# A change to a kernel

A Trainium2 kernel in raw Bass. Each change is traced through the code before it is run; then its result is given, and at the end why.

## The inputs

From the reference program:

~~~python
kernel_name = 'mk_recurrent_d1_jaxref_r4_8a3611'
~~~

The reference program's inputs, by name, type and shape:

~~~text
L0_attn_x: float32 [1, 4096, 256]
L0_attn_time_decay: float32 [256]
L0_attn_time_first: float32 [256]
L0_attn_time_mix_k: float32 [1, 1, 256]
L0_attn_time_mix_v: float32 [1, 1, 256]
L0_attn_time_mix_r: float32 [1, 1, 256]
L0_attn_Wk: float32 [256, 256]
L0_attn_Wv: float32 [256, 256]
L0_attn_Wr: float32 [256, 256]
L0_attn_Wo: float32 [256, 256]
L0_ffn_cn_w1: float32 [256, 256]
L0_ffn_cn_b1: float32 [256]
L0_ffn_cn_w2: float32 [256, 128]
L0_ffn_cn_b2: float32 [128]
L0_ffn_cn_w3: float32 [128, 64]
L0_ffn_cn_b3: float32 [64]
L0_ffn_cn_w4: float32 [64, 1]
L0_ffn_cn_b4: float32 [1]
L0_ffn_gc_w1: float32 [256, 128]
L0_ffn_gc_b1: float32 [128]
L0_ffn_gc_w2: float32 [128, 64]
L0_ffn_gc_b2: float32 [64]
L0_ffn_gc_w3: float32 [64, 1]
L0_ffn_gc_b3: float32 [1]
L0_ffn_adaptive_range: float32 [1]
~~~

## The kernel

This version passes the check below.

~~~python
from contextlib import ExitStack
import concourse.bass as bass
from concourse import mybir
F32 = mybir.dt.float32
ALU = mybir.AluOpType
ACT = mybir.ActivationFunctionType
AX_X = mybir.AxisListType.X
P = 128
EXP_LN_SET = "natural_log_exp_and_others"
LN_EPS = 1e-5
NEG_INF = -1e38
BASE_COUPLING = 0.1
CYCLES = 3
AHEAD = CYCLES
NET_LAG = (-AHEAD, 0, 1)
MIX_LAG = -1
WKV_LAG = 0
Y_LAG = 1
OUT_LAG = 2
TANH_RING = AHEAD + 1
DECAY, FIRST, MIX, CN_B1, CN_B2, CN_B3, CN_B4, GC_B1, GC_B2, GC_B3, RANGE, SIGN, NVEC = (
    0, 2, 4, 10, 12, 13, 14, 15, 16, 17, 18, 19, 20)
class Slot:
    def __init__(self, tiles, base, reg=None):
        self.tiles, self.base, self.reg = tiles, base, reg
    def live(self, lag):
        return 0 <= self.base - lag < self.tiles
    def count(self, lag, per_tile, k=0):
        const = per_tile * (self.base - lag) + k
        if self.reg is None:
            return max(0, min(const, per_tile * self.tiles))
        assert const > 0
        return self.reg * per_tile + const
    def round(self, chain, per_round, k=0):
        const = per_round * (self.base - max(NET_LAG[chain], 0) + 1) + k
        return const if self.reg is None else self.reg * per_round + const
    def tile(self, lag):
        return self.base - lag if self.reg is None else self.reg + (self.base - lag)
def rwkv_coupled_ffn(nc, x, vec, wk_t, wv_t, wr_t, wo_t, cn_w1, cn_w2, cn_w3, cn_w4, gc_w1, gc_w2, gc_w3, out):
    T, C = x.shape
    M = C // P
    TN = 512
    NT = T // TN
    SUB = TN // P
    D2 = cn_w2.shape[1]
    D3 = cn_w3.shape[1]
    SLOTS = NT + OUT_LAG
    LOOPS = ((OUT_LAG + 1, NT - AHEAD), (NT - AHEAD, NT + MIX_LAG))
    assert M == 2 and D2 == P and D3 == 64 and SUB * C == 2 * TN
    x_tiles = x.rearrange("(g s p) c -> g p s c", s=SUB, p=P)
    out_tiles = out.rearrange("(g s p) c -> g p s c", s=SUB, p=P)
    with ExitStack() as ctx:
        def sb(name, *shape):
            return ctx.enter_context(nc.sbuf_tensor(name, [P, *shape], F32))
        def sem(name):
            return ctx.enter_context(nc.semaphore(name))
        vecs = sb("vecs", NVEC)
        w_kvr = sb("w_kvr", 3, M, C)
        w_o = sb("w_o", M, C)
        w_c1 = sb("w_c1", M, C)
        w_c2 = sb("w_c2", M, D2)
        w_c3 = sb("w_c3", D3)
        w_c4 = sb("w_c4", P)
        w_g1 = sb("w_g1", M, D2)
        w_g2 = sb("w_g2", D3)
        w_g3 = sb("w_g3", P)
        ident = sb("ident", P)
        decay_pos = sb("decay_pos", M)
        decay = sb("decay", M)
        neg_first = sb("neg_first", M)
        half_b4 = sb("half_b4", 1)
        half_g3 = sb("half_g3", 1)
        beta = sb("beta", 1)
        alpha = sb("alpha", 1)
        range_sign = sb("range_sign", 1)
        base_sign = sb("base_sign", 1)
        stats = sb("stats", NT, SUB, 6)
        meanvar = sb("meanvar", NT, SUB, 2)
        var_eps = sb("var_eps", NT, SUB)
        power = sb("power", SUB)
        rstd = sb("rstd", NT, SUB)
        shift = sb("shift", NT, SUB)
        tile_sums = sb("tile_sums", M, NT)
        ctx_sum = sb("ctx_sum", M)
        ctx_mean = sb("ctx_mean", M)
        g_h1 = sb("g_h1", 1)
        g_h2 = sb("g_h2", 1)
        g_tanh = sb("g_tanh", 1)
        xt = sb("xt", M, 1 + T)
        diff = sb("diff", M, TN)
        mixed = sb("mixed", 3, M, TN)
        kv = sb("kv", 2, M, TN)
        r_tanh = sb("r_tanh", M, TN)
        rel = sb("rel", M, TN)
        ex = sb("ex", 4, M, TN)
        STATE_Y, TOKEN_Y, STATE_W, TOKEN_W = range(4)
        opq = sb("opq", 3, M, 1 + TN)
        b2v = sb("b2v", M, TN)
        den = sb("den", M, TN)
        num = sb("num", M, TN)
        rec = sb("rec", M, TN)
        y = sb("y", M, TN)
        num_r = sb("num_r", M, TN)
        h1 = [sb(f"h1_{c}", M, TN) for c in range(CYCLES)]
        h2 = [sb(f"h2_{c}", TN) for c in range(CYCLES)]
        h3 = [sb(f"h3_{c}", TN) for c in range(CYCLES)]
        tanh_0 = sb("tanh_0", TANH_RING, TN)
        tanh_c = [None] + [sb(f"tanh_{c}", TN) for c in range(1, CYCLES)]
        coup = [sb(f"coup_{c}", TN) for c in range(CYCLES)]
        turned = [b2v, sb("turned", M, TN)]
        state = [sb(f"state_{c}", M, TN) for c in range(CYCLES)]
        o_tanh = sb("o_tanh", SUB, C)
        gate = sb("gate", SUB, C)
        resid = sb("resid", SUB, C)
        XS = 4
        x_stage = ex[:, :, :, :].rearrange("p a m t -> p a (m t)").rearrange("p a (s c) -> p a s c", c=C)
        xn_stage = kv[:, :, :, :].rearrange("p a m t -> p a (m t)").rearrange("p a (s c) -> p a s c", c=C)
        ps = ctx.enter_context(nc.psum_tensor("ps", [P, 8, TN], F32))
        KVR_BANK = 2 * CYCLES
        GLOBAL_BANK = 2
        tok = ps[:, KVR_BANK:KVR_BANK + 2, :].rearrange("p b t -> p (b t)").rearrange("p (s c) -> p s c", c=C)
        s_vec = sem("vec_loaded")
        s_wc = sem("coupling_weights_loaded")
        s_wg = sem("global_weights_loaded")
        s_wt = sem("rwkv_weights_loaded")
        s_x = [sem(f"x_loaded_{i}") for i in range(XS)]
        s_zero = sem("ident_zeroed")
        s_ident = sem("ident_ready")
        s_init = sem("carries_ready")
        s_decay = sem("decay_ready")
        s_const = sem("constants_ready")
        s_power = sem("power_ready")
        s_stat = sem("stats_done")
        s_mv = sem("meanvar_done")
        s_ve = sem("variance_plus_eps_done")
        s_rstd = sem("rstd_done")
        s_shift = sem("shift_done")
        s_xn_v = sem("xn_vector_done")
        s_xn_s = sem("xn_scalar_done")
        s_xn_p = sem("xn_pool_done")
        s_xt = sem("xt_transposed")
        s_xe = sem("xt_stored")
        s_sum = sem("context_summed")
        s_mean = sem("context_mean_done")
        s_gp = sem("global_layer_done")
        s_ga = sem("global_act_done")
        s_alpha = sem("alpha_ready")
        s_diff = sem("diff_done")
        s_mix = sem("mix_done")
        s_kvr = sem("kvr_done")
        s_kv = sem("kv_stored")
        s_r = sem("r_stored")
        s_rt = sem("r_tanh_done")
        s_o = sem("o_scanned")
        s_rel = sem("rel_done")
        s_relu = sem("output_exponents_done")
        s_arg = sem("state_exponents_done")
        s_ex = sem("exps_done")
        s_b2v = sem("b2v_done")
        s_q = sem("q_scanned")
        s_p = sem("p_scanned")
        s_aq = sem("aq_done")
        s_ap = sem("ap_done")
        s_den = sem("den_done")
        s_bv = sem("bv_done")
        s_num = sem("num_done")
        s_numr = sem("num_times_r_done")
        s_carry = sem("carry_done")
        s_ln = sem("ln_done")
        s_rec = sem("rec_done")
        s_y = sem("y_done")
        s_h1 = [sem(f"h1_pre_{c}") for c in range(CYCLES)]
        s_h2 = [sem(f"h2_pre_{c}") for c in range(CYCLES)]
        s_h3 = [sem(f"h3_pre_{c}") for c in range(CYCLES)]
        s_lg = [sem(f"logit_{c}") for c in range(CYCLES)]
        s_g1 = [sem(f"h1_done_{c}") for c in range(CYCLES)]
        s_g2 = [sem(f"h2_done_{c}") for c in range(CYCLES)]
        s_g3 = [sem(f"h3_done_{c}") for c in range(CYCLES)]
        s_th = [sem(f"tanh_done_{c}") for c in range(CYCLES)]
        s_cs = [sem(f"coupling_done_{c}") for c in range(CYCLES)]
        s_mul = [sem(f"turn_done_{c}") for c in range(CYCLES)]
        s_st = [sem(f"state_done_{c}") for c in range(CYCLES)]
        s_tp = sem("out_transposed")
        s_ot = sem("o_tanh_done")
        s_gate = sem("gate_done")
        s_proj = sem("out_projected")
        s_z = sem("gated_done")
        s_xr = sem("residual_loaded")
        s_add = sem("sum_done")
        s_out = sem("out_stored")
        def last_round(chain, per_round, k):
            assert chain == 1
            return per_round * (NT + 1) + k
        def run_slots(eng, slot_body, drain=None):
            for j in range(LOOPS[0][0]):
                slot_body(Slot(NT, j))
            for first, end in LOOPS:
                with eng.Fori(0, end - first) as i:
                    slot_body(Slot(NT, first, i))
            if drain:
                drain(*(Slot(NT, j) for j in range(LOOPS[-1][1], SLOTS)))
            else:
                for j in range(LOOPS[-1][1], SLOTS):
                    slot_body(Slot(NT, j))
        def xt_cols(slot, lag, first=1):
            if slot.reg is None:
                at = (slot.base - lag) * TN + first
                return xt[:, :, at:at + TN]
            return xt[:, :, bass.ds(slot.reg * TN + ((slot.base - lag) * TN + first), TN)]
        def tanh_of(s, lag):
            if s.reg is None:
                return tanh_0[:, s.tile(lag) % TANH_RING, :]
            return tanh_0[:, :, :].rearrange("p r t -> p (r t)")[
                :, bass.ds((s.tile(lag) % TANH_RING) * TN, TN)]
        def turned_tile(s):
            if s.live(NET_LAG[0]):
                return tok
            return ps[:, 0:2, :].rearrange("p b t -> p (b t)").rearrange("p (s c) -> p s c", c=C)
        def prologue_cols(t):
            return xt[:, :, 1 + t * TN:1 + (t + 1) * TN]
        def source(slot, cycle, lag):
            return xt_cols(slot, lag) if cycle == 0 else state[cycle - 1][:, :, :]
        MIX_AFTER = 2
        PROLOGUE_NET = {1: [(0, 0)], 2: [(0, 1)], 3: [(0, 2)], 4: [(1, 0)], 5: [(1, 1)], 6: [(1, 2)],
                        7: [(2, 0), (2, 1), (2, 2)]}
        block = ctx.enter_context(nc.Block())
        @block.sync
        def _(sp):
            def rows(w):
                return w.rearrange("(k p) n -> p k n", p=P)
            def load_x(g):
                if g >= XS:
                    sp.wait_ge(s_xn_v, g - XS + 1)
                    sp.wait_ge(s_xn_s, 2 * (g - XS + 1))
                    sp.wait_ge(s_xn_p, g - XS + 1)
                sp.dma_start(x_stage[:, g % XS, :, :], x_tiles[g]).then_inc(s_x[g % XS], 16)
            def load_w(dst, src, loaded):
                sp.dma_start(dst, src).then_inc(loaded, 16)
            load_x(0)
            sp.dma_start(vecs[:, :], vec).then_inc(s_vec, 16)
            load_x(1)
            load_w(w_c1[:, :, :], rows(cn_w1), s_wc)
            load_x(2)
            load_w(w_c2[:, :, :], rows(cn_w2), s_wc)
            load_x(3)
            load_w(w_c3[:, :], cn_w3, s_wc)
            load_w(w_c4[0:D3, :], cn_w4, s_wc)
            load_x(4)
            load_w(w_g1[:, :, :], rows(gc_w1), s_wg)
            load_w(w_g2[:, :], gc_w2, s_wg)
            load_w(w_g3[0:D3, :], gc_w3, s_wg)
            load_x(5)
            for i, w in enumerate((wk_t, wv_t, wr_t)):
                load_w(w_kvr[:, i, :, :], rows(w), s_wt)
            load_x(6)
            load_w(w_o[:, :, :], rows(wo_t), s_wt)
            load_x(7)
            def slot_body(s):
                if s.live(OUT_LAG):
                    sp.wait_ge(s_out, s.count(OUT_LAG, 16))
                    sp.dma_start(resid[:, :, :], x_tiles[s.tile(OUT_LAG)]).then_inc(s_xr, 16)
                    if s.live(OUT_LAG - 1):
                        sp.wait_ge(s_add, s.count(OUT_LAG, 1, 1))
                        sp.dma_start(out_tiles[s.tile(OUT_LAG)], resid[:, :, :]).then_inc(s_out, 16)
                    else:
                        for h in range(2):
                            sp.wait_ge(s_add, NT + h)
                            sp.dma_start(out_tiles[NT - 1, :, 2 * h:2 * h + 2, :],
                                         resid[:, 2 * h:2 * h + 2, :]).then_inc(s_out, 16)
            run_slots(sp, slot_body)
            sp.wait_ge(s_out, 16 * (NT + 1))
        @block.gpsimd
        def _(pool):
            nc.gpsimd.memset(ident[:, :], 0.0).then_inc(s_zero, 1)
            pool.wait_ge(s_zero, 1)
            nc.gpsimd.affine_select(out=ident[:, :], in_=ident[:, :], compare_op=ALU.not_equal, fill=1.0,
                                    base=0, pattern=[[-1, P]], channel_multiplier=1).then_inc(s_ident, 1)
            nc.gpsimd.memset(xt[:, :, 0:1], 0.0).then_inc(s_init, 1)
            nc.gpsimd.memset(opq[:, 0, :, 0:1], NEG_INF).then_inc(s_init, 1)
            nc.gpsimd.memset(opq[:, 1:3, :, 0:1], 0.0).then_inc(s_init, 1)
            pool.wait_ge(s_init, 3)
            nc.gpsimd.memset(power[:, :], -0.5).then_inc(s_power, 1)
            pool.wait_ge(s_power, 1)
            def inverse_std(g):
                pool.wait_ge(s_mv, SUB * (g + 1))
                nc.gpsimd.tensor_scalar(var_eps[:, g, :], meanvar[:, g, :, 1], 1.0, LN_EPS, ALU.mult,
                                        ALU.add).then_inc(s_ve, 1)
                pool.wait_ge(s_ve, g + 1)
                nc.gpsimd.tensor_tensor(rstd[:, g, :], var_eps[:, g, :], power[:, :], ALU.pow).then_inc(s_rstd, 1)
            def difference(s):
                if s.live(MIX_LAG):
                    pool.wait_ge(s_mix, s.count(MIX_LAG, 3 * M))
                    nc.gpsimd.tensor_tensor(diff[:, :, :], xt_cols(s, MIX_LAG), xt_cols(s, MIX_LAG, 0),
                                            ALU.subtract).then_inc(s_diff, 1)
            inverse_std(0)
            for g in range(NT):
                if g + 1 < NT:
                    inverse_std(g + 1)
                pool.wait_ge(s_shift, g + 1)
                if g >= 2:
                    pool.wait_ge(s_xt, M * (g - 1))
                nc.gpsimd.tensor_scalar(xn_stage[:, g % 2, 1, :], x_stage[:, g % XS, 1, :], rstd[:, g, 1:2],
                                        shift[:, g, 1:2], ALU.mult, ALU.add).then_inc(s_xn_p, 1)
                if g == MIX_AFTER:
                    pool.wait_ge(s_xe, M)
                    difference(Slot(NT, MIX_LAG))
            pool.wait_ge(s_xe, M * NT)
            def slot_body(s):
                difference(s)
                if s.live(OUT_LAG) and s.live(OUT_LAG - 1):
                    pool.wait_ge(s_xr, s.count(OUT_LAG, 16, 16))
                    pool.wait_ge(s_z, s.count(OUT_LAG, 2, 2))
                    nc.gpsimd.tensor_tensor(resid[:, :, :], gate[:, :, :], resid[:, :, :],
                                            ALU.add).then_inc(s_add, 1)
            run_slots(pool, slot_body)
        @block.scalar
        def _(act):
            act.wait_ge(s_vec, 16)
            nc.scalar.activation(decay_pos[:, :], vecs[:, DECAY:DECAY + M], ACT.Exp).then_inc(s_decay, 1)
            act.wait_ge(s_const, 7)
            def gelu1(c, round_start):
                for m in range(M):
                    act.wait_ge(s_h1[c], round_start(c, M, m + 1))
                    nc.scalar.activation(h1[c][:, m, :], ps[:, 2 * c + m, :], ACT.Gelu,
                                         bias=vecs[:, CN_B1 + m:CN_B1 + m + 1]).then_inc(s_g1[c], 1)
            def gelu2(c, round_start):
                act.wait_ge(s_h2[c], round_start(c, 1, 1))
                nc.scalar.activation(h2[c][:, :], ps[:, 2 * c, :], ACT.Gelu,
                                     bias=vecs[:, CN_B2:CN_B2 + 1]).then_inc(s_g2[c], 1)
            def gelu3(c, round_start):
                act.wait_ge(s_h3[c], round_start(c, 1, 1))
                nc.scalar.activation(h3[c][0:D3, :], ps[0:D3, 2 * c + 1, :], ACT.Gelu,
                                     bias=vecs[0:D3, CN_B3:CN_B3 + 1]).then_inc(s_g3[c], 1)
            def tanh_logit(c, round_start, dst):
                act.wait_ge(s_lg[c], round_start(c, 1, 1))
                nc.scalar.activation(dst, ps[:, 2 * c, :], ACT.Tanh, scale=0.5,
                                     bias=half_b4[:, :]).then_inc(s_th[c], 1)
            def prologue_round(c, per_round, k):
                return k
            def normalise(g):
                act.wait_ge(s_shift, g + 1)
                if g >= 2:
                    act.wait_ge(s_xt, M * (g - 1))
                for k in range(SUB // 2, SUB):
                    nc.scalar.activation(xn_stage[:, g % 2, k, :], x_stage[:, g % XS, k, :], ACT.Identity,
                                         bias=shift[:, g, k:k + 1], scale=rstd[:, g, k:k + 1]
                                         ).then_inc(s_xn_s, 1)
            def store_xt(g):
                for m in range(M):
                    act.wait_ge(s_xt, M * g + m + 1)
                    nc.scalar.activation(xt[:, m, 1 + g * TN:1 + (g + 1) * TN], ps[:, KVR_BANK + m, :],
                                         ACT.Identity, accum_out=tile_sums[:, m, g:g + 1]).then_inc(s_xe, 1)
            nc.scalar.preload_act_table(ACT.Gelu)
            normalise(0)
            for g in range(NT):
                if g + 1 < NT:
                    normalise(g + 1)
                store_xt(g)
                for layer, t in PROLOGUE_NET.get(g, ()):
                    (gelu1, gelu2, gelu3)[layer](t, prologue_round)
            def store_k(s, m):
                act.wait_ge(s_kvr, s.count(WKV_LAG, 6, m + 1))
                act.wait_ge(s_rel, s.count(WKV_LAG, 1))
                nc.scalar.copy(kv[:, 0, m, :], ps[:, KVR_BANK + m, :]).then_inc(s_kv, 1)
            act.wait_ge(s_gp, 1)
            nc.scalar.activation(g_h1[:, :], ps[:, GLOBAL_BANK, 0:1], ACT.Gelu,
                                 bias=vecs[:, GC_B1:GC_B1 + 1]).then_inc(s_ga, 1)
            tanh_logit(0, prologue_round, tanh_0[:, 0, :])
            act.wait_ge(s_gp, 2)
            nc.scalar.activation(g_h2[0:D3, :], ps[0:D3, GLOBAL_BANK, 1:2], ACT.Gelu,
                                 bias=vecs[0:D3, GC_B2:GC_B2 + 1]).then_inc(s_ga, 1)
            tanh_logit(2, prologue_round, tanh_0[:, 2, :])
            act.wait_ge(s_gp, 3)
            nc.scalar.activation(g_tanh[:, :], ps[:, GLOBAL_BANK, 2:3], ACT.Tanh, scale=0.5,
                                 bias=half_g3[:, :]).then_inc(s_ga, 1)
            store_k(Slot(NT, 0), 0)
            store_k(Slot(NT, 0), 1)
            tanh_logit(1, prologue_round, tanh_0[:, 1, :])
            act.wait_ge(s_alpha, 2)
            for c in range(1, CYCLES):
                act.wait_ge(s_th[c], 1)
            def coupling(s, c):
                lag = max(NET_LAG[c], 0)
                if s.live(lag):
                    if c == 0:
                        act.wait_ge(s_th[0], max(1, s.base - AHEAD + 2) + (0 if s.reg is None else s.reg))
                        th = tanh_of(s, 0)
                    elif s.reg is None and s.tile(lag) == NT - 1 and c == 2:
                        act.wait_ge(s_th[1], last_round(1, 1, 1))
                        th = tanh_c[1][:, :]
                    else:
                        act.wait_ge(s_th[c], s.round(c, 1, 1))
                        th = tanh_c[c][:, :]
                    act.wait_ge(s_mul[c], s.count(lag, 1))
                    nc.scalar.activation(coup[c][:, :], th, ACT.Identity, scale=beta[:, :],
                                         bias=alpha[:, :]).then_inc(s_cs[c], 1)
            def store_v(s, m):
                if s.live(WKV_LAG):
                    act.wait_ge(s_kvr, s.count(WKV_LAG, 6, M + m + 1))
                    act.wait_ge(s_bv, s.count(WKV_LAG, 1))
                    nc.scalar.copy(kv[:, 1, m, :], ps[:, KVR_BANK + m, :]).then_inc(s_kv, 1)
            def log_den(s):
                if s.live(Y_LAG):
                    act.wait_ge(s_den, s.count(Y_LAG, 1, 1))
                    act.wait_ge(s_y, s.count(Y_LAG, 1))
                    nc.scalar.activation(rec[:, :, :], den[:, :, :], ACT.Ln).then_inc(s_ln, 1)
            def reciprocal(s):
                if s.live(Y_LAG):
                    act.wait_ge(s_ln, s.count(Y_LAG, 1, 1))
                    nc.scalar.activation(rec[:, :, :], rec[:, :, :], ACT.Exp, scale=-1.0).then_inc(s_rec, 1)
            def output_exponents(s):
                if s.live(WKV_LAG):
                    act.wait_ge(s_rel, s.count(WKV_LAG, 1, 1))
                    for m in range(M):
                        nc.scalar.activation(ex[:, STATE_Y, m, :], rel[:, m, :], ACT.Relu, scale=-1.0,
                                             bias=vecs[:, FIRST + m:FIRST + m + 1]).then_inc(s_relu, 1)
                        nc.scalar.activation(ex[:, TOKEN_Y, m, :], rel[:, m, :], ACT.Relu,
                                             bias=neg_first[:, m:m + 1]).then_inc(s_relu, 1)
            def store_r(s):
                if s.live(WKV_LAG):
                    for m in range(M):
                        act.wait_ge(s_kvr, s.count(WKV_LAG, 6, 2 * M + m + 1))
                        act.wait_ge(s_numr, s.count(WKV_LAG, 1))
                        nc.scalar.copy(r_tanh[:, m, :], ps[:, KVR_BANK + m, :]).then_inc(s_r, 1)
            def exponentials(s):
                if s.live(WKV_LAG):
                    for i, (kind, scale) in enumerate(((STATE_W, 1.0), (TOKEN_W, -1.0))):
                        act.wait_ge(s_arg, s.count(WKV_LAG, 2 * M, M * (i + 1)))
                        nc.scalar.activation(ex[:, kind, :, :], ex[:, kind, :, :], ACT.Exp,
                                             scale=scale).then_inc(s_ex, 1)
                    act.wait_ge(s_relu, s.count(WKV_LAG, 2 * M, 2 * M))
                    nc.scalar.activation(ex[:, 0:2, :, :], ex[:, 0:2, :, :], ACT.Exp, scale=-1.0).then_inc(s_ex, 1)
            def tanh_r(s):
                if s.live(WKV_LAG):
                    act.wait_ge(s_r, s.count(WKV_LAG, M, M))
                    nc.scalar.activation(r_tanh[:, :, :], r_tanh[:, :, :], ACT.Tanh, scale=0.5).then_inc(s_rt, 1)
            def tanh_out(s):
                if s.live(OUT_LAG):
                    for h in range(2):
                        act.wait_ge(s_tp, s.count(OUT_LAG, 2, h + 1))
                        act.wait_ge(s_gate, s.count(OUT_LAG, 2))
                        nc.scalar.activation(o_tanh[:, 2 * h:2 * h + 2, :], turned_tile(s)[:, 2 * h:2 * h + 2, :],
                                             ACT.Tanh, scale=0.5).then_inc(s_ot, 1)
            def exp_session(s):
                if s.live(WKV_LAG) or s.live(Y_LAG):
                    nc.scalar.preload_act_table_set(EXP_LN_SET)
                    log_den(s)
                    store_v(s, 0)
                    reciprocal(s)
                    store_v(s, 1)
                    output_exponents(s)
                    store_r(s)
                    exponentials(s)
                    nc.scalar.preload_act_table(ACT.Gelu)
            def slot_body(s):
                nets = [c for c in (2, 1, 0) if s.live(NET_LAG[c])]
                if s.base > 0:
                    for m in range(M):
                        store_k(s, m)
                coupling(s, 0)
                exp_session(s)
                tanh_r(s)
                for c in (2, 0):
                    if c in nets:
                        gelu1(c, s.round)
                tanh_out(s)
                if 1 in nets:
                    gelu1(1, s.round)
                for layer in (gelu2, gelu3):
                    for c in nets:
                        layer(c, s.round)
                for c in nets:
                    tanh_logit(c, s.round, tanh_of(s, NET_LAG[0]) if c == 0 else tanh_c[c][:, :])
                for c in (2, 1):
                    coupling(s, c)
            def drain(a, b, c):
                for m in range(M):
                    store_k(a, m)
                coupling(a, 0)
                exp_session(a)
                gelu1(1, a.round)
                gelu1(2, a.round)
                tanh_out(a)
                gelu2(1, a.round)
                tanh_r(a)
                gelu2(2, a.round)
                gelu3(1, a.round)
                tanh_logit(1, a.round, tanh_c[1][:, :])
                coupling(a, 1)
                gelu3(2, a.round)
                tanh_logit(2, a.round, tanh_c[2][:, :])
                coupling(a, 2)
                nc.scalar.preload_act_table_set(EXP_LN_SET)
                log_den(b)
                reciprocal(b)
                nc.scalar.preload_act_table(ACT.Gelu)
                gelu1(1, last_round)
                gelu2(1, last_round)
                tanh_out(b)
                gelu3(1, last_round)
                tanh_logit(1, last_round, tanh_c[1][:, :])
                coupling(b, 2)
                tanh_out(c)
            run_slots(act, slot_body, drain)
        @block.vector
        def _(dve):
            V = nc.vector
            dve.wait_ge(s_vec, 16)
            V.tensor_scalar(neg_first[:, :], vecs[:, FIRST:FIRST + M], -1.0, None, ALU.mult).then_inc(s_const, 1)
            V.tensor_scalar(half_b4[:, :], vecs[:, CN_B4:CN_B4 + 1], 0.5, None, ALU.mult).then_inc(s_const, 1)
            V.tensor_scalar(half_g3[:, :], vecs[:, GC_B3:GC_B3 + 1], 0.5, None, ALU.mult).then_inc(s_const, 1)
            V.tensor_tensor(range_sign[:, :], vecs[:, RANGE:RANGE + 1], vecs[:, SIGN:SIGN + 1],
                            ALU.mult).then_inc(s_const, 1)
            V.tensor_scalar(base_sign[:, :], vecs[:, SIGN:SIGN + 1], BASE_COUPLING, None,
                            ALU.mult).then_inc(s_const, 1)
            dve.wait_ge(s_const, 4)
            V.tensor_scalar(beta[:, :], range_sign[:, :], 0.3, None, ALU.mult).then_inc(s_const, 1)
            dve.wait_ge(s_decay, 1)
            V.tensor_scalar(decay[:, :], decay_pos[:, :], -1.0, None, ALU.mult).then_inc(s_const, 1)
            def tile_stats(g):
                dve.wait_ge(s_x[g % XS], 16 * (g // XS + 1))
                for k in range(SUB):
                    V.bn_stats(stats[:, g, k, :], x_stage[:, g % XS, k, :]).then_inc(s_stat, 1)
                for k in range(SUB):
                    dve.wait_ge(s_stat, SUB * g + k + 1)
                    V.bn_aggr(meanvar[:, g, k, :], stats[:, g, k, :]).then_inc(s_mv, 1)
            def tile_shift(g):
                dve.wait_ge(s_rstd, g + 1)
                V.scalar_tensor_tensor(out=shift[:, g, :], in0=meanvar[:, g, :, 0], scalar=-1.0,
                                       in1=rstd[:, g, :], op0=ALU.mult, op1=ALU.mult).then_inc(s_shift, 1)
            def mix(s):
                if s.live(MIX_LAG):
                    prev = xt_cols(s, MIX_LAG, 0)
                    dve.wait_ge(s_diff, s.count(MIX_LAG, 1, 1))
                    for w in range(3):
                        dve.wait_ge(s_kvr, max(0, s.count(MIX_LAG, 6, 2 * w - 4)) if s.reg is None else
                                    s.count(MIX_LAG, 6, 2 * w - 4))
                        for m in range(M):
                            V.scalar_tensor_tensor(out=mixed[:, w, m, :], in0=diff[:, m, :],
                                                   scalar=vecs[:, MIX + M * w + m:MIX + M * w + m + 1],
                                                   in1=prev[:, m, :], op0=ALU.mult, op1=ALU.add
                                                   ).then_inc(s_mix, 1)
            tile_stats(0)
            tile_stats(1)
            tile_shift(0)
            for g in range(NT):
                if g + 2 < NT:
                    tile_stats(g + 2)
                if g + 1 < NT:
                    tile_shift(g + 1)
                if g >= 2:
                    dve.wait_ge(s_xt, M * (g - 1))
                V.tensor_scalar(xn_stage[:, g % 2, 0, :], x_stage[:, g % XS, 0, :], meanvar[:, g, 0, 0:1],
                                rstd[:, g, 0:1], ALU.subtract, ALU.mult).then_inc(s_xn_v, 1)
                if g == MIX_AFTER:
                    mix(Slot(NT, MIX_LAG))
            dve.wait_ge(s_wt, 16 * 4)
            V.tensor_scalar(w_o[:, :, :], w_o[:, :, :], 0.25, None, ALU.mult).then_inc(s_const, 1)
            dve.wait_ge(s_xe, M * NT)
            V.tensor_reduce(ctx_sum[:, :], tile_sums[:, :, :], AX_X, ALU.add).then_inc(s_sum, 1)
            dve.wait_ge(s_sum, 1)
            V.tensor_scalar(ctx_mean[:, :], ctx_sum[:, :], 1.0 / T, None, ALU.mult).then_inc(s_mean, 1)
            dve.wait_ge(s_ga, 3)
            V.tensor_tensor(alpha[:, :], range_sign[:, :], g_tanh[:, :], ALU.mult).then_inc(s_alpha, 1)
            dve.wait_ge(s_alpha, 1)
            V.scalar_tensor_tensor(out=alpha[:, :], in0=alpha[:, :], scalar=0.7, in1=base_sign[:, :],
                                   op0=ALU.mult, op1=ALU.add).then_inc(s_alpha, 1)
            def update(s, c):
                lag = c
                if s.live(lag):
                    last = s.reg is None and s.tile(lag) == NT - 1
                    src = h1[0][:, :, :] if last and c == 2 else source(s, c, lag)
                    dst = h1[0] if last and c == 1 else state[c]
                    dve.wait_ge(s_cs[c], s.count(lag, 1, 1))
                    if c:
                        dve.wait_ge(s_st[c - 1], s.count(lag, M, M))
                    if c == 0 and s.live(OUT_LAG):
                        dve.wait_ge(s_st[2], s.count(OUT_LAG, M, M))
                    tu = turned[c % 2]
                    V.tensor_tensor(tu[:, :, :], coup[c][:, :].unsqueeze(1).to_broadcast([P, M, TN]), src,
                                    ALU.mult).then_inc(s_mul[c], 1)
                    dve.wait_ge(s_mul[c], s.count(lag, 1, 1))
                    if dst is h1[0]:
                        dve.wait_ge(s_h2[0], NT - AHEAD + 1)
                    elif c + 1 < CYCLES:
                        dve.wait_ge(s_h1[c + 1], s.count(lag, M, M))
                        if s.live(lag + 1):
                            dve.wait_ge(s_st[c + 1], s.count(lag + 1, M, M))
                    else:
                        dve.wait_ge(s_tp, s.count(lag, 2))
                    V.tensor_tensor(dst[:, 0, :], src[:, 0, :], tu[:, 1, :], ALU.add).then_inc(s_st[c], 1)
                    V.tensor_tensor(dst[:, 1, :], src[:, 1, :], tu[:, 0, :], ALU.subtract).then_inc(s_st[c], 1)
            O, PN, Q = 0, 1, 2
            def maxima(s):
                if s.live(WKV_LAG):
                    for m in range(M):
                        dve.wait_ge(s_kv, s.count(WKV_LAG, 2 * M, m + 1))
                        dve.wait_ge(s_carry, s.count(WKV_LAG, 1))
                        V.tensor_tensor_scan(opq[:, O, m, 1:1 + TN], decay[:, m:m + 1].to_broadcast([P, TN]),
                                             kv[:, 0, m, :], opq[:, O, m, 0:1], ALU.add, ALU.max).then_inc(s_o, 1)
            def exponents(s):
                if s.live(WKV_LAG):
                    dve.wait_ge(s_o, s.count(WKV_LAG, M, M))
                    dve.wait_ge(s_relu, s.count(WKV_LAG, 2 * M))
                    V.tensor_tensor(rel[:, :, :], opq[:, O, :, 0:TN], kv[:, 0, :, :],
                                    ALU.subtract).then_inc(s_rel, 1)
                    dve.wait_ge(s_rel, s.count(WKV_LAG, 1, 1))
                    for kind, op in ((STATE_W, ALU.min), (TOKEN_W, ALU.max)):
                        for m in range(M):
                            V.tensor_scalar(ex[:, kind, m, :], rel[:, m, :], decay[:, m:m + 1], 0.0, ALU.add,
                                            op).then_inc(s_arg, 1)
            def recurrences(s):
                if s.live(WKV_LAG):
                    dve.wait_ge(s_ex, s.count(WKV_LAG, 3, 2))
                    dve.wait_ge(s_st[0], s.count(0, M, M))
                    dve.wait_ge(s_kv, s.count(WKV_LAG, 2 * M, 2 * M))
                    V.tensor_tensor(b2v[:, :, :], ex[:, TOKEN_W, :, :], kv[:, 1, :, :], ALU.mult).then_inc(s_b2v, 1)
                    for m in range(M):
                        V.tensor_tensor_scan(opq[:, Q, m, 1:1 + TN], ex[:, STATE_W, m, :], ex[:, TOKEN_W, m, :],
                                             opq[:, Q, m, 0:1], ALU.mult, ALU.add).then_inc(s_q, 1)
                    dve.wait_ge(s_b2v, s.count(WKV_LAG, 1, 1))
                    for m in range(M):
                        V.tensor_tensor_scan(opq[:, PN, m, 1:1 + TN], ex[:, STATE_W, m, :], b2v[:, m, :],
                                             opq[:, PN, m, 0:1], ALU.mult, ALU.add).then_inc(s_p, 1)
            def gate_state(s):
                if s.live(OUT_LAG):
                    dve.wait_ge(s_add, s.count(OUT_LAG, 1))
                    for h in range(2):
                        dve.wait_ge(s_ot, s.count(OUT_LAG, 2, h + 1))
                        V.scalar_tensor_tensor(out=gate[:, 2 * h:2 * h + 2, :], in0=o_tanh[:, 2 * h:2 * h + 2, :],
                                               scalar=1.0, in1=turned_tile(s)[:, 2 * h:2 * h + 2, :], op0=ALU.add,
                                               op1=ALU.mult).then_inc(s_gate, 1)
            def denominator(s):
                if s.live(WKV_LAG):
                    dve.wait_ge(s_ex, s.count(WKV_LAG, 3, 3))
                    dve.wait_ge(s_q, s.count(WKV_LAG, M, M))
                    dve.wait_ge(s_ln, s.count(WKV_LAG, 1))
                    V.tensor_tensor(den[:, :, :], ex[:, STATE_Y, :, :], opq[:, Q, :, 0:TN],
                                    ALU.mult).then_inc(s_aq, 1)
                    dve.wait_ge(s_p, s.count(WKV_LAG, M, M))
                    dve.wait_ge(s_numr, s.count(WKV_LAG, 1))
                    V.tensor_tensor(num[:, :, :], ex[:, STATE_Y, :, :], opq[:, PN, :, 0:TN],
                                    ALU.mult).then_inc(s_ap, 1)
                    dve.wait_ge(s_aq, s.count(WKV_LAG, 1, 1))
                    V.tensor_tensor(den[:, :, :], ex[:, TOKEN_Y, :, :], den[:, :, :], ALU.add).then_inc(s_den, 1)
            def numerator(s):
                if s.live(WKV_LAG):
                    V.tensor_tensor(b2v[:, :, :], ex[:, TOKEN_Y, :, :], kv[:, 1, :, :], ALU.mult).then_inc(s_bv, 1)
                    dve.wait_ge(s_ap, s.count(WKV_LAG, 1, 1))
                    V.tensor_copy(opq[:, :, :, 0:1], opq[:, :, :, TN:TN + 1]).then_inc(s_carry, 1)
                    dve.wait_ge(s_bv, s.count(WKV_LAG, 1, 1))
                    V.tensor_tensor(num[:, :, :], num[:, :, :], b2v[:, :, :], ALU.add).then_inc(s_num, 1)
            def wkv_output(s):
                if s.live(Y_LAG):
                    dve.wait_ge(s_rec, s.count(Y_LAG, 1, 1))
                    dve.wait_ge(s_numr, s.count(Y_LAG, 1, 1))
                    dve.wait_ge(s_proj, s.count(Y_LAG, 2))
                    V.tensor_tensor(y[:, :, :], num_r[:, :, :], rec[:, :, :], ALU.mult).then_inc(s_y, 1)
            def times_r(s):
                if s.live(WKV_LAG):
                    dve.wait_ge(s_num, s.count(WKV_LAG, 1, 1))
                    dve.wait_ge(s_rt, s.count(WKV_LAG, 1, 1))
                    if s.live(Y_LAG):
                        dve.wait_ge(s_y, s.count(Y_LAG, 1, 1))
                    V.scalar_tensor_tensor(out=num_r[:, :, :], in0=r_tanh[:, :, :], scalar=1.0, in1=num[:, :, :],
                                           op0=ALU.add, op1=ALU.mult).then_inc(s_numr, 1)
            def gated(s, h):
                if s.live(OUT_LAG):
                    dve.wait_ge(s_gate, s.count(OUT_LAG, 2, h + 1))
                    dve.wait_ge(s_proj, s.count(OUT_LAG, 2, h + 1))
                    V.tensor_tensor(gate[:, 2 * h:2 * h + 2, :], tok[:, 2 * h:2 * h + 2, :],
                                    gate[:, 2 * h:2 * h + 2, :], ALU.mult).then_inc(s_z, 1)
            def slot_body(s):
                update(s, 2)
                update(s, 1)
                maxima(s)
                exponents(s)
                update(s, 0)
                mix(s)
                recurrences(s)
                gate_state(s)
                denominator(s)
                numerator(s)
                wkv_output(s)
                times_r(s)
                for h in range(2):
                    gated(s, h)
            def drain(a, b, c):
                update(a, 2)
                update(a, 1)
                maxima(a)
                exponents(a)
                update(a, 0)
                recurrences(a)
                gate_state(a)
                denominator(a)
                update(b, 1)
                numerator(a)
                wkv_output(a)
                times_r(a)
                for h in range(2):
                    gated(a, h)
                update(b, 2)
                gate_state(b)
                wkv_output(b)
                for h in range(2):
                    gated(b, h)
                update(c, 2)
                gate_state(c)
                dve.wait_ge(s_xr, 16 * NT)
                for h in range(2):
                    gated(c, h)
                    dve.wait_ge(s_z, 2 * (NT - 1) + h + 1)
                    V.tensor_tensor(resid[:, 2 * h:2 * h + 2, :], gate[:, 2 * h:2 * h + 2, :],
                                    resid[:, 2 * h:2 * h + 2, :], ALU.add).then_inc(s_add, 1)
            run_slots(dve, slot_body, drain)
        @block.tensor
        def _(pe):
            mm = nc.tensor.matmul
            pe.wait_ge(s_ident, 1)
            def layer1(c, round_start, src, ready=None):
                if ready:
                    pe.wait_ge(*ready)
                pe.wait_ge(s_th[c], round_start(c, 1, 0))
                for m in range(M):
                    for k in range(M):
                        last = mm(ps[:, 2 * c + m, :], w_c1[:, k, m * P:(m + 1) * P], src[:, k, :],
                                  start=(k == 0), stop=(k == M - 1))
                    last.then_inc(s_h1[c], 1)
            def layer2(c, round_start):
                pe.wait_ge(s_g1[c], round_start(c, M, M))
                for k in range(M):
                    last = mm(ps[:, 2 * c, :], w_c2[:, k, :], h1[c][:, k, :], start=(k == 0), stop=(k == M - 1))
                last.then_inc(s_h2[c], 1)
            def layer3(c, round_start):
                pe.wait_ge(s_g2[c], round_start(c, 1, 1))
                mm(ps[0:D3, 2 * c + 1, :], w_c3[:, :], h2[c][:, :], start=True, stop=True).then_inc(s_h3[c], 1)
            def logits(c, round_start):
                pe.wait_ge(s_g3[c], round_start(c, 1, 1))
                mm(ps[:, 2 * c, :], w_c4[0:D3, :], h3[c][0:D3, :], start=True, stop=True).then_inc(s_lg[c], 1)
            def prologue_round(c, per_round, k):
                return k
            def prologue_net(step):
                for layer, t in PROLOGUE_NET.get(step, ()):
                    if layer == 0:
                        layer1(t, prologue_round, prologue_cols(t), (s_xe, M * (t + 1)))
                    else:
                        (layer2, layer3)[layer - 1](t, prologue_round)
            for g in range(NT):
                pe.wait_ge(s_xn_v, g + 1)
                pe.wait_ge(s_xn_p, g + 1)
                pe.wait_ge(s_xn_s, 2 * (g + 1))
                for m in range(M):
                    if g >= 1:
                        pe.wait_ge(s_xe, M * (g - 1) + m + 1)
                    for k in range(SUB):
                        last = nc.tensor.transpose(ps[:, KVR_BANK + m, k * P:(k + 1) * P],
                                                   xn_stage[:, g % 2, k, m * P:(m + 1) * P], ident[:, :])
                    last.then_inc(s_xt, 1)
                if g == 0:
                    pe.wait_ge(s_wc, 16 * 4)
                prologue_net(g)
            def project(s, w, m):
                pe.wait_ge(s_mix, s.count(WKV_LAG, 3 * M, M * (w + 1)))
                if w == 0:
                    pe.wait_ge(s_z, s.count(OUT_LAG, 2))
                else:
                    pe.wait_ge(s_kv, s.count(WKV_LAG, 2 * M, M * (w - 1) + m + 1))
                for k in range(M):
                    last = mm(ps[:, KVR_BANK + m, :], w_kvr[:, w, k, m * P:(m + 1) * P],
                              mixed[:, w, k, :], start=(k == 0), stop=(k == M - 1))
                last.then_inc(s_kvr, 1)
            pe.wait_ge(s_wg, 16 * 3)
            pe.wait_ge(s_wt, 16 * 4)
            pe.wait_ge(s_xe, M * NT)
            logits(0, prologue_round)
            pe.wait_ge(s_mean, 1)
            for m in range(M):
                last = mm(ps[:, GLOBAL_BANK, 0:1], w_g1[:, m, :], ctx_mean[:, m:m + 1], start=(m == 0),
                          stop=(m == 1))
            last.then_inc(s_gp, 1)
            logits(2, prologue_round)
            pe.wait_ge(s_ga, 1)
            mm(ps[0:D3, GLOBAL_BANK, 1:2], w_g2[:, :], g_h1[:, :], start=True, stop=True).then_inc(s_gp, 1)
            project(Slot(NT, 0), 0, 0)
            pe.wait_ge(s_ga, 2)
            mm(ps[:, GLOBAL_BANK, 2:3], w_g3[0:D3, :], g_h2[0:D3, :], start=True, stop=True).then_inc(s_gp, 1)
            project(Slot(NT, 0), 0, 1)
            pe.wait_ge(s_ga, 3)
            logits(1, prologue_round)
            pe.wait_ge(s_const, 8)
            def turn_state(s):
                if s.live(OUT_LAG):
                    pe.wait_ge(s_st[2], s.count(OUT_LAG, M, M))
                    if not s.live(NET_LAG[0]):
                        pe.wait_ge(s_th[0], NT - AHEAD + 1)
                    for h in range(2):
                        if s.live(NET_LAG[0]):
                            pe.wait_ge(s_r, s.count(WKV_LAG, M, h + 1))
                            pe.wait_ge(s_z, s.count(OUT_LAG, 2))
                        pe.wait_ge(s_gate, s.count(OUT_LAG, 2))
                        for k in (2 * h, 2 * h + 1):
                            for m in range(M):
                                last = nc.tensor.transpose(turned_tile(s)[:, k, m * P:(m + 1) * P],
                                                           state[2][:, m, k * P:(k + 1) * P], ident[:, :])
                        last.then_inc(s_tp, 1)
            def project_out(s, h):
                if s.live(OUT_LAG):
                    pe.wait_ge(s_y, s.count(OUT_LAG, 1, 1))
                    if s.live(NET_LAG[0]):
                        pe.wait_ge(s_gate, s.count(OUT_LAG, 2, h + 1))
                    else:
                        pe.wait_ge(s_r, s.count(WKV_LAG, M, h + 1))
                        pe.wait_ge(s_z, s.count(OUT_LAG, 2))
                    for k in (2 * h, 2 * h + 1):
                        for m in range(M):
                            last = mm(tok[:, k, :], y[:, m, k * P:(k + 1) * P], w_o[:, m, :],
                                      start=(m == 0), stop=(m == M - 1))
                    last.then_inc(s_proj, 1)
            def slot_body(s):
                nets = [c for c in (2, 1, 0) if s.live(NET_LAG[c])]
                if s.live(WKV_LAG):
                    for w in range(3):
                        for m in range(M):
                            if s.base > 0 or w > 0:
                                project(s, w, m)
                if 2 in nets:
                    layer1(2, s.round, state[1], (s_st[1], s.count(1, M, M)))
                if 0 in nets:
                    layer1(0, s.round, xt_cols(s, NET_LAG[0]))
                turn_state(s)
                if 1 in nets:
                    layer1(1, s.round, state[0], (s_st[0], s.count(0, M, M)))
                for c in nets:
                    layer2(c, s.round)
                for h in range(2):
                    project_out(s, h)
                for layer in (layer3, logits):
                    for c in nets:
                        layer(c, s.round)
            def drain(a, b, c):
                for w in range(3):
                    for m in range(M):
                        project(a, w, m)
                layer1(2, a.round, state[1], (s_st[1], a.count(1, M, M)))
                turn_state(a)
                layer1(1, a.round, state[0], (s_st[0], a.count(0, M, M)))
                layer2(1, a.round)
                layer2(2, a.round)
                layer3(1, a.round)
                project_out(a, 0)
                logits(1, a.round)
                project_out(a, 1)
                layer3(2, a.round)
                logits(2, a.round)
                layer1(1, last_round, h1[0], (s_st[1], M * NT))
                layer2(1, last_round)
                turn_state(b)
                project_out(b, 0)
                layer3(1, last_round)
                project_out(b, 1)
                logits(1, last_round)
                for h in range(2):
                    project_out(c, h)
                turn_state(c)
            run_slots(pe, slot_body, drain)
def kernel(**inputs):
    import numpy as np
    import concourse.bacc as bacc
    from concourse import mybir as _mybir
    from concourse.bass_utils import run_bass_kernel_spmd as run
    a = {k: np.asarray(v) for k, v in inputs.items()}
    x = a["L0_attn_x"]
    T, C = x.shape[1:]
    def chunks(v):
        return np.ascontiguousarray(v.reshape(-1, P).T)
    vec = np.zeros((P, NVEC), np.float32)
    vec[:, DECAY:DECAY + 2] = chunks(a["L0_attn_time_decay"])
    vec[:, FIRST:FIRST + 2] = chunks(a["L0_attn_time_first"])
    for i, n in enumerate("kvr"):
        vec[:, MIX + 2 * i:MIX + 2 * i + 2] = chunks(a[f"L0_attn_time_mix_{n}"])
    vec[:, CN_B1:CN_B1 + 2] = chunks(a["L0_ffn_cn_b1"])
    vec[:, CN_B2] = a["L0_ffn_cn_b2"]
    vec[0:64, CN_B3] = a["L0_ffn_cn_b3"]
    vec[:, CN_B4] = a["L0_ffn_cn_b4"]
    vec[:, GC_B1] = a["L0_ffn_gc_b1"]
    vec[0:64, GC_B2] = a["L0_ffn_gc_b2"]
    vec[:, GC_B3] = a["L0_ffn_gc_b3"]
    vec[:, RANGE] = a["L0_ffn_adaptive_range"]
    vec[0:64, SIGN] = 1.0
    vec[64:P, SIGN] = -1.0
    arrays = {
        "x": x.reshape(T, C), "vec": vec,
        "wk_t": a["L0_attn_Wk"].T, "wv_t": a["L0_attn_Wv"].T, "wr_t": a["L0_attn_Wr"].T, "wo_t": a["L0_attn_Wo"].T,
        "cn_w1": a["L0_ffn_cn_w1"], "cn_w2": a["L0_ffn_cn_w2"], "cn_w3": a["L0_ffn_cn_w3"],
        "cn_w4": np.repeat(a["L0_ffn_cn_w4"], P, axis=1),
        "gc_w1": a["L0_ffn_gc_w1"], "gc_w2": a["L0_ffn_gc_w2"],
        "gc_w3": np.repeat(a["L0_ffn_gc_w3"], P, axis=1),
    }
    arrays = {k: np.ascontiguousarray(v) for k, v in arrays.items()}
    nc = bacc.Bacc("TRN2", target_bir_lowering=False, num_devices=1)
    args = [nc.dram_tensor(k, v.shape, _mybir.dt.from_np(v.dtype), kind="ExternalInput").ap()
            for k, v in arrays.items()]
    out = nc.dram_tensor("out", (T, C), F32, kind="ExternalOutput").ap()
    rwkv_coupled_ffn(nc, *args, out)
    r = run(nc, [arrays], core_ids=[0])
    return r.results[0]["out"].reshape(1, T, C)
~~~

## The check

Each version is built for the chip and then run in the instruction-level simulator with its race detector on. The run must end, and the outputs must be finite and agree with the reference within bounds. A version can fail by a data race, a semaphore race, a deadlock, NaN or inf, wrong values, a read of memory that it has not written, or a refusal by the build. The simulator fills memory that was never written with NaN and refuses most reads of bytes that still belong to an earlier tile.

## Change 1, to the kernel above

~~~diff
--- before.py
+++ after.py
@@ -112,6 +112,7 @@
         o_tanh = sb("o_tanh", SUB, C)
         gate = sb("gate", SUB, C)
         resid = sb("resid", SUB, C)
+        last_resid = mixed[:, 0, :, :].rearrange("p m t -> p (m t)").rearrange("p (s c) -> p s c", c=C)
         XS = 4
         x_stage = ex[:, :, :, :].rearrange("p a m t -> p a (m t)").rearrange("p a (s c) -> p a s c", c=C)
         xn_stage = kv[:, :, :, :].rearrange("p a m t -> p a (m t)").rearrange("p a (s c) -> p a s c", c=C)
@@ -186,6 +187,7 @@
         s_proj = sem("out_projected")
         s_z = sem("gated_done")
         s_xr = sem("residual_loaded")
+        s_xl = sem("last_residual_loaded")
         s_add = sem("sum_done")
         s_out = sem("out_stored")
         def last_round(chain, per_round, k):
@@ -259,15 +261,18 @@
                 if s.live(OUT_LAG):
                     sp.wait_ge(s_out, s.count(OUT_LAG, 16))
                     sp.dma_start(resid[:, :, :], x_tiles[s.tile(OUT_LAG)]).then_inc(s_xr, 16)
-                    if s.live(OUT_LAG - 1):
-                        sp.wait_ge(s_add, s.count(OUT_LAG, 1, 1))
-                        sp.dma_start(out_tiles[s.tile(OUT_LAG)], resid[:, :, :]).then_inc(s_out, 16)
-                    else:
-                        for h in range(2):
-                            sp.wait_ge(s_add, NT + h)
-                            sp.dma_start(out_tiles[NT - 1, :, 2 * h:2 * h + 2, :],
-                                         resid[:, 2 * h:2 * h + 2, :]).then_inc(s_out, 16)
-            run_slots(sp, slot_body)
+                    sp.wait_ge(s_add, s.count(OUT_LAG, 1, 1))
+                    sp.dma_start(out_tiles[s.tile(OUT_LAG)], resid[:, :, :]).then_inc(s_out, 16)
+            def drain(a, b, c):
+                slot_body(a)
+                sp.wait_ge(s_kvr, 6 * NT)
+                sp.dma_start(last_resid, x_tiles[NT - 1]).then_inc(s_xl, 16)
+                slot_body(b)
+                for h in range(2):
+                    sp.wait_ge(s_add, NT + h)
+                    sp.dma_start(out_tiles[NT - 1, :, 2 * h:2 * h + 2, :],
+                                 last_resid[:, 2 * h:2 * h + 2, :]).then_inc(s_out, 16)
+            run_slots(sp, slot_body, drain)
             sp.wait_ge(s_out, 16 * (NT + 1))
         @block.gpsimd
         def _(pool):
@@ -490,10 +495,6 @@
                 gelu3(2, a.round)
                 tanh_logit(2, a.round, tanh_c[2][:, :])
                 coupling(a, 2)
-                nc.scalar.preload_act_table_set(EXP_LN_SET)
-                log_den(b)
-                reciprocal(b)
-                nc.scalar.preload_act_table(ACT.Gelu)
                 gelu1(1, last_round)
                 gelu2(1, last_round)
                 tanh_out(b)
@@ -685,6 +686,16 @@
                 times_r(s)
                 for h in range(2):
                     gated(s, h)
+            def last_reciprocal(h):
+                half = slice(h * TN // 2, (h + 1) * TN // 2)
+                dve.wait_ge(s_den, NT)
+                V.reciprocal(rec[:, :, half], den[:, :, half]).then_inc(s_rec, 1)
+            def last_output(h):
+                half = slice(h * TN // 2, (h + 1) * TN // 2)
+                dve.wait_ge(s_rec, NT + h)
+                dve.wait_ge(s_numr, NT)
+                dve.wait_ge(s_proj, 2 * (NT - 1))
+                V.tensor_tensor(y[:, :, half], num_r[:, :, half], rec[:, :, half], ALU.mult).then_inc(s_y, 1)
             def drain(a, b, c):
                 update(a, 2)
                 update(a, 1)
@@ -701,18 +712,21 @@
                 for h in range(2):
                     gated(a, h)
                 update(b, 2)
+                last_reciprocal(0)
+                last_output(0)
                 gate_state(b)
-                wkv_output(b)
+                last_reciprocal(1)
+                last_output(1)
                 for h in range(2):
                     gated(b, h)
                 update(c, 2)
                 gate_state(c)
-                dve.wait_ge(s_xr, 16 * NT)
+                dve.wait_ge(s_xl, 16)
                 for h in range(2):
                     gated(c, h)
                     dve.wait_ge(s_z, 2 * (NT - 1) + h + 1)
-                    V.tensor_tensor(resid[:, 2 * h:2 * h + 2, :], gate[:, 2 * h:2 * h + 2, :],
-                                    resid[:, 2 * h:2 * h + 2, :], ALU.add).then_inc(s_add, 1)
+                    V.tensor_tensor(last_resid[:, 2 * h:2 * h + 2, :], gate[:, 2 * h:2 * h + 2, :],
+                                    last_resid[:, 2 * h:2 * h + 2, :], ALU.add).then_inc(s_add, 1)
             run_slots(dve, slot_body, drain)
         @block.tensor
         def _(pe):
@@ -806,7 +820,10 @@
                         last.then_inc(s_tp, 1)
             def project_out(s, h):
                 if s.live(OUT_LAG):
-                    pe.wait_ge(s_y, s.count(OUT_LAG, 1, 1))
+                    if s.reg is None and s.tile(OUT_LAG) == NT - 1:
+                        pe.wait_ge(s_y, NT + h)
+                    else:
+                        pe.wait_ge(s_y, s.count(OUT_LAG, 1, 1))
                     if s.live(NET_LAG[0]):
                         pe.wait_ge(s_gate, s.count(OUT_LAG, 2, h + 1))
                     else:
~~~

### Trace

1. The diff in order, with C = 256, TN = 512 and NT = 8 (`load_x` runs to 7), so the drain slots are a = 7, b = 8, c = 9.
   - `last_resid` is a view of `mixed[:, 0]`, [128, 4, 256].
   - There is a new semaphore `s_xl`.
   - SP: `slot_body` loses its split branch. A new `drain` loads `last_resid` after `s_kvr` 48 and stores it in two halves.
   - ACT drain: `log_den(b)`, `reciprocal(b)` and two table preloads are removed.
   - DVE: `last_reciprocal` and `last_output` work by column halves on `rec`, `den`, `y`, and increment `s_rec` and `s_y`.
   - DVE drain: the first half comes before `gate_state(b)`, the second after it. The final add uses `last_resid` and `s_xl`.
   - PE `project_out`: for tile 7 the wait becomes `s_y >= NT + h`.

2. The view. `mixed[:, 0, :, :]` holds 2*512 = 1024 contiguous floats per partition, and `(s c)` with c = 256 gives s = 4, the shape of `x_tiles[7]`. Nothing is allocated.
   Does anyone still use those bytes when the load starts? The writer is `mix`, whose last tile is 7, in slot 6. The readers are `project(s, 0, m)`, the last in PE `drain(a)`. SP waits `s_kvr, 6 * NT` = 48, the total of 8 tiles times 6, so the final increment follows every read, and each projection waited on `s_mix`. Only DVE later touches `last_resid`. The bytes are free.

3. SP counts. Slot a handles tile 5: `s_out` 80, load, `s_add` 6, store to 96. Slot b handles tile 6: `s_out` 96, load making `s_xr` 112, `s_add` 7, store to 112. The two last halves wait `s_add` 8 and 9 and bring `s_out` to 144, which equals the final `16 * (NT + 1)`.
   Up to three stores share `s_out` in flight. The Trainium skill's DMA page warns that a partial count on a shared semaphore names no particular transfer. After slot b's wait the only remaining wait is 144, the sum of all increments, so it can be met only by all of them. The other intermediate waits, 80 and 96, have no later store issued yet.

4. Can SP's wait on `s_kvr` 48 hold up its own supply? PE `project(a, 0, m)` needs `s_z` = 10, the gating of tile 4. Later ones need `s_kv`, stored by ACT in slot a. None needs tile 6's residual. Pool's add for tile 6 needs `s_xr` 112, which comes from SP slot b after 48. DVE `gate_state(c)` needs that add (`s_add` 7), long after tile 7's projections. No cycle arises.

5. The removed ACT block. It took with it the waits on `s_den` 8 and `s_y` 7, and increments of `s_ln` and `s_rec` to 8.
   - `s_ln` waiters: `denominator(a)` and `reciprocal(a)` need count 7, supplied by `log_den(a)` on tile 6.
   - `s_rec` waiters: `wkv_output(a)` needs 7, supplied by `reciprocal(a)`. The later counts are taken over by DVE.
   - Table: `exp_session(a)` ends with the preload of Gelu, and no Exp or Ln follows, so the following functions have the same table as before.
   - Did later ACT writes rely on those waits? `gelu1(1, last_round)` waits on `s_h1[1]`, whose layer waited for `s_st[1]` 16. `tanh_logit(1, last_round)` overwrites `tanh_c[1]`, whose reader `coupling(a, 1)` raised `s_cs[1]` to 8, needed by `update(b, 1)` before that same `s_st[1]`. `tanh_out(b)` has its own `s_gate` 12. Order survives.

6. `last_reciprocal(0)`: `V.reciprocal(rec[:, :, 0:256], den[:, :, 0:256])`, SBUF to SBUF on VectorE, operands [128, 2, 256].
   Producer of `den`: the add raising `s_den` to 8, waited for explicitly.
   Previous users of `rec`: ACT's Exp at `s_rec` 7, waited in `wkv_output(a)`; the multiply in `wkv_output(a)`, which raises `s_y` to 7 and is waited for by `times_r(a)` with `s.count(Y_LAG, 1, 1)` = 7. So the overwrite comes after the read. The increments 8 and 9 from DVE follow its own observation of 7, so no ACT increment can stand in for them.

7. `last_output(0)` waits `s_rec` 8, `s_numr` 8 (from `times_r(a)`) and `s_proj` 14, then writes `y[:, :, 0:256]`. The 14 covers both `project_out(b, h)` reads of tile 6.
   Does moving this wait ahead of `gate_state(b)` deadlock? PE before `s_proj` 14: `layer1(1, last_round)` needs `update(b, 1)`, issued earlier; `layer2` needs ACT `gelu1`; `turn_state(b)` needs `s_st[2]` 14 from `update(b, 2)`, issued just before, and `s_gate` 12 from `gate_state(a)`.
   `project_out(b, h)` takes the else branch (8 + 3 = 11, not live): `s_r` 16 and `s_z` 12 from `gated(a)`. Between the halves `layer3(1, last_round)` needs `gelu2`, which ACT issues before `tanh_out(b)`. Nothing requires `s_gate` 13, so DVE is released.

8. Second half. `last_reciprocal(1)` writes columns 256:512 of both m rows, disjoint from the half that `last_output(0)` reads. Could interleaved strides be mistaken for overlap? Addresses per partition are 256..511 and 768..1023 against 0..255 and 512..767; no byte is shared. `last_output(1)` waits `s_rec` 9 and raises `s_y` to 9.

9. PE for tile 7: the test `s.tile(OUT_LAG) == NT - 1` holds only at c with `reg` None, and waits are 8 and 9. Half h reads `y` columns `k * P` for k = 2h, 2h+1, that is 0..255 and 256..511, matching DVE's halves. It also needs `s_z` 14 from `gated(b)`, which follows `last_output(1)` on DVE, so PE cannot overwrite `tok` early. Slot b keeps `s_y` 7, tile 6. Bank use is unchanged: `tok` half 0 in bank 6, half 1 in bank 7.

10. The final add. `s_xl` 16 is raised by the one load of `last_resid`, so the data has landed. `gate_state(c)` waits `s_add` 7, after Pool's last read of `gate`; DVE then raises 8 and 9. Pool does nothing in slot c since `s.live(1)` is 9 - 1 = 8, not live. In-place add waits on `s_z` 15 and 16, and SP stores after the matching `s_add`. The old `s_xr` 128 wait has gone together with its load.

11. Values: 1/den replaces exp(-ln den), the same quantity with no table error, and `den` is the finished sum as before. Forecast: the version should pass. The riskiest access is the early write of `y` and `rec` in the drain, closed by `dve.wait_ge(s_proj, 2 * (NT - 1))` for PE's reads and by the `s_y` wait in `times_r(a)` for `rec`.

Verdict before the run: it passes the check (chance of passing: 93 in 100).

### Result

The version passed the check.

## Why change 1 passed

A near version deadlocked:

~~~text
DeadlockException: Deadlock detected!
simulate(): machine quiescent with 5 timeline(s) still parked — deadlock:
  The program has branches, so an instruction said to be still to come may never run.
  Core 0: PL is stuck at I-312 (EventSemaphore, just before kernel.py:318): residual_loaded (Sem191) is 112 and must be >= 128. Everything found on this core that adds to it has run; SP I-141 (DMACopy, kernel.py:263) is the last in program order.
  Core 0: DVE is stuck at I-2660 (EventSemaphore, just after kernel.py:728): barrier_Pool_Activation_PE_DVE_SP_release (Sem97) is 0 and must be >= 1. PL I-2665 (EventSemaphore) would add 4, but comes 5 instructions after I-312, where PL is stuck.
[cut]
~~~

From that version to this one:

~~~diff
--- before.py
+++ after.py
@@ -313,5 +313,5 @@
             def slot_body(s):
                 difference(s)
-                if s.live(OUT_LAG):
+                if s.live(OUT_LAG) and s.live(OUT_LAG - 1):
                     pool.wait_ge(s_xr, s.count(OUT_LAG, 16, 16))
                     pool.wait_ge(s_z, s.count(OUT_LAG, 2, 2))
~~~

The decisive rule comes from the code: a wait must not exceed what the increments can supply. The changed SP `drain` runs `slot_body` only for a and b, and the last tile is loaded into `last_resid` under `s_xl`. `resid` is therefore loaded for tiles 0 to 6 only, and `s_xr` ends at 7 * 16 = 112.

Pool calls `run_slots(pool, slot_body)` with no drain of its own, so it still visits the slot with base 9. There `s.live(OUT_LAG)` holds (9 - 2 = 7), and `s.count(OUT_LAG, 16, 16)` would be 128. The line `if s.live(OUT_LAG) and s.live(OUT_LAG - 1):` keeps Pool out, because 9 - 1 = 8 is not below NT = 8. DVE performs the last sum instead.

The near version dropped the second condition. Its message shows the result: Pool stuck with `residual_loaded` at 112 where 128 was needed, everything found that adds to it already run, and DVE parked at the final barrier behind Pool.

The guard also stands in the kernel before the change. There the SP slot body still issued an eighth load, so 128 would have been reached. By removing that load, the change made the guard necessary for ending at all.

The trace in hindsight. The forecast was right. Step 10 decided it: "Pool does nothing in slot c since `s.live(1)` is 9 - 1 = 8, not live", with the old 128 wait on `s_xr` gone together with its load. That is exactly the condition the near version lacked.

Step 2 is false in "Only DVE later touches `last_resid`": SP also reads it in the two final stores, which step 10 orders behind `s_add` 8 and 9. The other counts agree with the code: `s_out` 144, `s_kvr` 48, `s_proj` 14, `s_y` 8 and 9, `s_z` 15 and 16.

The pass settles for the simulator the doubts about the early `rec` and `y` writes and the reuse of `mixed`. A run on a chip: not run.

To carry over. When a change moves the last iteration's load to another buffer and semaphore, recount the old semaphore's final value. Then check that every engine still running the generic slot body is guarded out of that iteration.
